# A change to a kernel

A Trainium2 kernel in raw Bass. Each change is traced through the code before it is run; then its result is given, and at the end why.

## The inputs

From the reference program:

~~~python
kernel_name = 'mk_flamingo_gated_d2_seqx_r4_afc3c6'
~~~

The reference program's inputs, by name, type and shape:

~~~text
x: float32 [32, 100, 256]
ctx_768: float32 [32, 361, 192]
mask_BxS2_bk0: bool [32, 361]
g_xattn: float32 [2]
g_ffn: float32 [2]
L0_xattn_Wq: float32 [256, 512]
L0_xattn_Wk: float32 [192, 512]
L0_xattn_Wv: float32 [192, 512]
L0_xattn_Wo: float32 [512, 256]
L0_xattn_bo: float32 [256]
L0_ffn_moe_router: float32 [256, 8]
L0_ffn_moe_w13: float32 [8, 256, 1024]
L0_ffn_moe_w2: float32 [8, 512, 256]
L1_xattn_ln_x_g: float32 [192]
L1_xattn_ln_x_b: float32 [192]
L1_xattn_ln_l_g: float32 [256]
L1_xattn_ln_l_b: float32 [256]
L1_xattn_qn_g: float32 [64]
L1_xattn_kn_g: float32 [64]
L1_xattn_Wq: float32 [256, 256]
L1_xattn_Wkv: float32 [512, 192]
L1_xattn_Wlkv: float32 [512, 256]
L1_xattn_Wo: float32 [256, 256]
L1_xattn_bo: float32 [256]
L1_ffn_Wg: float32 [16, 256]
L1_ffn_W1: float32 [16, 256, 256]
L1_ffn_b1: float32 [16, 256]
L1_ffn_W2: float32 [16, 256, 256]
L1_ffn_b2: float32 [16, 256]
L1_ffn_W3: float32 [16, 256, 256]
L1_ffn_b3: float32 [16, 256]
~~~

## The kernel

This version passes the check below. Parts that the changes do not touch are left out, as marked.

~~~python
from contextlib import ExitStack
import numpy as np
import concourse.bass as bass
from concourse import mybir
F32 = mybir.dt.float32
I32 = mybir.dt.int32
U32 = mybir.dt.uint32
U8 = mybir.dt.uint8
ALU = mybir.AluOpType
ACT = mybir.ActivationFunctionType
AX = mybir.AxisListType.X
B, N, D = 32, 100, 256
# ... lines 13 to 33 left out
class Lane:
# ... lines 35 to 42 left out
    def wait(self, eng, rnd, event):
# ... lines 44 to 47 left out
        eng.wait_ge(self.sem, value)
class Group:
# ... lines 50 to 54 left out
    def wait(self, eng, rnd, event):
        self.of[event].wait(eng, rnd, event)
def settle(eng, c):
    eng.sem_inc(c["settled"], 1)
def emit(steps, name, eng, base):
    for engine, off, fn in steps:
        if engine == name:
            fn(eng, base + off)
def run_rounds(name, eng, prologue, iteration, epilogue, rounds, unroll, head, tail):
    emit(prologue, name, eng, 0)
    for i in range(head):
        emit(iteration(i, i), name, eng, i)
    assert (rounds - head - tail) % unroll == 0
    bodies = [iteration(None, head + j) for j in range(unroll)]
    if any(e == name for body in bodies for e, _, _ in body):
        with eng.Fori(head, rounds - tail - unroll + 1, unroll) as i:
            for j, body in enumerate(bodies):
                emit(body, name, eng, i + j)
    for i in range(rounds - tail, rounds):
        emit(iteration(i, i), name, eng, i)
    emit(epilogue, name, eng, rounds)
# ... lines 76 to 115 left out
def load_expert_weights(eng, a, c, n):
    w = c["expert_w"]
    if n == 0:
        w13 = w[:, 0:E0 * 2 * 2 * F0].rearrange("p (e k f) -> p e k f", e=E0, k=2)
        w2 = w[:, E0 * 4 * F0:E0 * 4 * F0 + E0 * 4 * D].rearrange("p (e k d) -> p e k d", e=E0, k=4)
        for e in range(E0):
            eng.dma_start(w13[:, e], a["L0_ffn_moe_w13"][e].rearrange("(k p) f -> p k f", p=P)).then_inc(c["x0_ready"].sem, 16)
            eng.dma_start(w2[:, e], a["L0_ffn_moe_w2"][e].rearrange("(k p) d -> p k d", p=P)).then_inc(c["x0_ready"].sem, 16)
# ... lines 124 to 126 left out
    for e in range(E1):
        eng.dma_start(w13[:, e, :, 0:F1], a["L1_ffn_W1T"][e].rearrange("(k p) f -> p k f", p=P)).then_inc(c["x1_ready"].sem, 16)
        eng.dma_start(w13[:, e, :, F1:2 * F1], a["L1_ffn_W3T"][e].rearrange("(k p) f -> p k f", p=P)).then_inc(c["x1_ready"].sem, 16)
        eng.dma_start(w2[:, e], a["L1_ffn_W2T"][e].rearrange("(k p) d -> p k d", p=P)).then_inc(c["x1_ready"].sem, 16)
    return 3 * E1
def setup(nc, maker, a, dram, c):
    stack = ExitStack()
    with stack:
# ... lines 135 to 140 left out
        st = lane("setup_stores", ["s"], 16)
        w_ready = c["w_ready"]
        with nc.Block() as block:
# ... lines 144 to 194 left out
            def _(s):
                pool.wait(s, 0, "i")
                for n in range(2):
# ... lines 198 to 200 left out
                    for at in range(0, blocks, P):
                        m = min(P, blocks - at)
                        s.dma_start(full[at:at + m], empty[0:m].rearrange("p r c -> p (r c)")).then_inc(st.sem, 16)
                        st.seen += 1
                    s.dma_start(dram[f"xn{n}"][TOKENS:TOKENS + SPARE], zero[:, :]).then_inc(st.sem, 16)
                    s.dma_start(dram[f"acc{n}"][TOKENS:TOKENS + SPARE], zero[:, :]).then_inc(st.sem, 16)
                    st.seen += 2
                s.wait_ge(w_ready.sem, 16 * c["w_loads"])
                act.post(s.activation(c["tg"][:, :], c["gates"][:, :], ACT.Tanh), "tg")
                s.wait_ge(st.sem, 16 * st.seen)
def attention(nc, maker, a, dram, c, layer):
    L0 = layer == 0
# ... lines 213 to 223 left out
    with stack:
# ... lines 225 to 232 left out
        st = sb("st" + L, [N, 6])
# ... lines 234 to 334 left out
        def free_bank(eng, b, par, use):
# ... lines 336 to 346 left out
            (P_act if owner[prev] == "act" else P_dve).wait(eng, back, prev)
# ... lines 348 to 373 left out
        def p_norm0(steps, off, par):
            def add(e, fn):
                steps.append((e, off, fn))
            layer_norm(add, x[:, par, :], xn[:, par, :], st, mv, rstd, N_dve, N_pool,
# ... lines 378 to 433 left out
        def p_norm1(steps, off, par):
# ... lines 435 to 464 left out
            layer_norm(add, x[:, par, :], xn[:, par, :], st, mv, rstd, N_dve, N_pool,
                       ("stat", "mv", "ve", "rstd", "xn"), lambda v, b: ld_x.wait(v, b, "x"))
            layer_norm(add, xn[:, par, :], xl[:, par, :], st, mv, rstd, N_dve, N_pool,
# ... lines 468 to 516 left out
        def p_rms(steps, off, par, part):
            r, n, last = (slice(0, 3), 3, "kv1") if part == "A" else (slice(3, 5), 2, "kv3")
            qk = kv[:, par, r, 0:I1]
            def ac(s, b):
                P_act.wait(s, b, last)
                P_dve.wait(s, b - 1, "ss" + part)
                P_act.post(s.activation(sq[:, r, :], qk, ACT.Square), "sq" + part)
            def d1(v, b):
                P_act.wait(v, b, "sq" + part)
                P_dve.post(v.tensor_reduce(ss[:, r, :], sq[:, r, :].rearrange("p j (h d) -> p j h d", h=H1), AX, ALU.add),
                           "ss" + part)
            def g1(g, b):
                P_dve.wait(g, b, "ss" + part)
                settle(g, c)
                P_pool.post(g.tensor_scalar(rk[:, r, :], ss[:, r, :], 1.0 / DH, RMS_EPS ** 2, ALU.mult, ALU.max), "ms" + part)
                P_pool.wait(g, b, "ms" + part)
                P_pool.post(g.tensor_tensor(rk[:, r, :], rk[:, r, :], neghalf[0:CH, 0:1].unsqueeze(2).to_broadcast([CH, n, H1]),
                                            ALU.pow), "rk" + part)
            def d2(v, b):
                P_pool.wait(v, b, "rk" + part)
                rows = qk.rearrange("p j (h d) -> p j h d", h=H1)
                scale = rk[:, r, :].unsqueeze(3).to_broadcast([CH, n, H1, DH])
                P_dve.post(v.tensor_tensor(rows, rows, scale, ALU.mult), "kn" + part)
# ... lines 540 to 808 left out
        def load_c(steps, off, par):
            def sp(s, b):
                if L0:
                    P_pe.wait(s, b - 2, "v2")
                    ld_c.wait(s, b - 1, "c")
                    settle(s, c)
                    s.dma_start(cT[:, par, :, 0:S], a["ctxT"][b].rearrange("(k p) s -> p k s", p=CK)).then_inc(ld_c.sem, 16)
                    return
                P_pe.wait(s, b - 2, "ct1")
                settle(s, c)
                N_pool.wait(s, b - 2, "mb")
                ld_c.wait(s, b - 1, "m")
                settle(s, c)
                rows = a["ctx_768"][b]
                s.dma_start(ctx[:, par, 0:2, :], rows[0:2 * CH].rearrange("(j p) c -> p j c", p=CH)).then_inc(ld_c.sem, 16)
                s.dma_start(ctx[0:S - 2 * CH, par, 2, :], rows[2 * CH:S]).then_inc(ld_c.sem, 16)
                s.dma_start(m8[:, par, :], a["mask"][b].partition_broadcast(N)).then_inc(ld_c.sem, 16)
            steps.append(("sp", off, sp))
        WEIGH = 4
        def project(steps, off, par, part):
            for f, *args in ([[(p_xt0,), (p_k0, 0), (p_k0, 1)], [(p_q0,)], [(p_bias,), (p_k0, 2), (p_k0, 3), (p_v0, 0)],
                              [(p_v0, 1), (p_v0, 2)]] if L0 else
                             [[(p_t1,), (p_qkv1, 0), (p_qkv1, 1), (p_qkv1, 2), (p_rms, "A"), (p_qkv1, 3), (p_qkv1, 4),
                               (p_rms, "B"), (p_bias,)]])[part]:
                f(steps, off, par, *args)
        p_norm = p_norm0 if L0 else p_norm1
        def prologue():
            steps = []
            for b in range(3):
                load_x(steps, b, b % 2)
                load_c(steps, b, b % 2)
            p_norm(steps, 0, 0)
            for part in range(pairs if L0 else 1):
                project(steps, 0, 0, part)
            if L0:
                x_scores(steps, 0, 0, 0)
            p_norm(steps, 1, 1)
            return steps
        def iteration(i, par):
            par %= 2
            nxt, nx2, nx3 = (i is None or i + k < B for k in (1, 2, 3))
            prv, pr2 = (i is None or i >= k for k in (1, 2))
            steps = []
            def last(fn):
                if prv:
                    fn(steps, -1, 1 - par)
            def scores(p):
                if p < pairs:
                    x_scores(steps, 0, par, p)
                elif nxt:
                    x_scores(steps, 1, 1 - par, 0)
            def values(p):
                if p >= 0:
                    x_values(steps, 0, par, p)
                elif prv:
                    x_values(steps, -1, 1 - par, pairs - 1)
            if nx3:
                load_x(steps, 3, 1 - par)
            if L0:
                for p in range(pairs):
                    x_norm(steps, 0, par, p)
                    if nxt:
                        project(steps, 1, 1 - par, p)
                    if p == 1:
                        last(y_out)
                    if p == 3:
                        last(y_transpose)
                    scores(p + 1)
                    if p == 3:
                        last(y_route)
                    values(p - 1)
                    x_transpose(steps, 0, par, p)
                    if p == 2 and nx2:
                        p_norm(steps, 2, par)
                last(y_dispatch)
            else:
                def made(ok, fn, off, half, *args):
                    got = []
                    if ok:
                        fn(got, off, half, *args)
                    return {e: [x for x in got if x[0] == e] for e in ("pe", "dve", "act", "pool")}
                s0, s1 = (made(True, x_scores, 0, par, p) for p in range(2))
                n0, n1 = (made(True, x_norm, 0, par, p) for p in range(2))
                t0, t1 = (made(True, x_transpose, 0, par, p) for p in range(2))
                v0, v1 = made(True, x_values, 0, par, 0), made(prv, x_values, -1, 1 - par, 1)
                tr = made(nxt, p_t1, 1, 1 - par)
                q, kv0, kv1, kv2, kv3 = (made(nxt, p_qkv1, 1, 1 - par, j) for j in range(nch + 1))
                ra, rb = (made(nxt, p_rms, 1, 1 - par, part) for part in "AB")
                xbias, kt = made(nxt, p_bias, 1, 1 - par), made(True, p_qkt1, 0, par)
                norm = made(nx2, p_norm, 2, par)
                yo, yt, yr = (made(prv, fn, -1, 1 - par) for fn in (y_out, y_transpose, y_route))
                yw, yd = (made(pr2, fn, -2, par) for fn in (y_route, y_dispatch))
                for stage in (v1, tr, yd, kt, yo, s0, q, kv0, s1, yt, kv1, yr, t0, kv2, kv3, v0, t1):
                    steps += stage["pe"]
                for stage in (v1, tr, kt, q, s0, kv0, yt, s1, kv1, yr, ra, t0, kv2, kv3, rb, v0, t1):
                    steps += stage["act"]
                nd, rad, rbd, yod = norm["dve"], ra["dve"], rb["dve"], yo["dve"]
                route, weigh = yr["dve"][:-WEIGH], yw["dve"][-WEIGH:]
                def with_route(part, each):
                    for st in part:
                        steps.append(st)
                        steps.extend(route[:each])
                        del route[:each]
# ... lines 912 to 927 stand in the diff
            return steps
        def epilogue():
            steps = []
            last = (B - 1) % 2
            x_values(steps, -1, last, pairs - 1)
            if not L0:
                before = []
                y_route(before, -2, 1 - last)
                steps += [x for x in before if x[0] == "dve"][-WEIGH:]
                y_dispatch(steps, -2, 1 - last)
            for f in (y_out, y_store, y_transpose, y_route, y_dispatch):
                f(steps, -1, last)
            return steps
        def rounds(name, eng):
            run_rounds(name, eng, prologue(), iteration, epilogue(), B, 2, 4, 4)
        with nc.Block() as block:
            @block.sync
            def _(s):
                init.wait(s, 0, "i")
                rounds("sp", s)
                s.wait_ge(st_x.sem, B * 32)
            @block.scalar
            def _(s):
                init.wait(s, 0, "i")
                rounds("act", s)
            @block.vector
            def _(v):
                v.memset(qz[:, :, :, :], 0.0)
                v.memset(prob[:, :, :], 0.0)
                for e in range(experts_n):
                    v.memset(c["base"][:, e:e + 1], float(e * REGION))
                if L0:
                    v.memset(cT[:, :, :, :], 0.0)
                else:
                    v.memset(ctx[:, :, :, :], 0.0)
                    v.memset(mb[:, :, 0:N], 0.0)
                    v.memset(mb[:, :, N:CH], NEG)
                    v.memset(mb[:, :, CH + S:K1], NEG)
                    v.memset(gmax[:, :], -1.0)
                    v.tensor_scalar(c["token"][:, :], c["token"][:, :], float(-TOKENS), None, ALU.add)
                init.post(v.memset((vv if L0 else kv)[:, :, :, :], 0.0), "i")
                init.wait(v, 0, "i")
                rounds("dve", v)
            @block.tensor
            def _(t):
                init.wait(t, 0, "i")
                rounds("pe", t)
            @block.gpsimd
            def _(g):
                init.wait(g, 0, "i")
                rounds("pool", g)
                g.wait_ge(st_s.sem, B * topk * 16)
        for g in (N_dve, N_pool, P_dve, P_act, P_pool, P_pe, X_pool, Y_pe, Y_dve, Y_act, Y_pool, X_pe, X_dve, X_act):
            for l in g.lanes if isinstance(g, Group) else [g]:
                assert l.seen % len(l.events) == 0, l.events
def experts(nc, maker, a, dram, c, layer):
    L0 = layer == 0
    L = str(layer)
    E, topk, F = (E0, TOP0, F0) if L0 else (E1, TOP1, F1)
    NT = most_tiles(E, topk)
    table, acc, xn_rows = dram[f"table{layer}"], dram[f"acc{layer}"], dram[f"xn{layer}"]
    ident = c["ident"]
    w = c["expert_w"]
    w13 = w[:, 0:E * 4 * F].rearrange("p (e k f) -> p e k f", e=E, k=2)
    w2 = w[:, E * 4 * F:E * 4 * F + E * (F // P) * D].rearrange("p (e k d) -> p e k d", e=E, k=F // P)
    KF = F // P
    LOOK = 3
    NTX = NT + LOOK + 1
    RING = 8
    stack = ExitStack()
    with stack:
        sb, ps, lane = maker(stack)
        psX = ps("psX" + L, [P, 512])
        psG = ps("psG" + L, [P, 2, 512])
        psU = ps("psU" + L, [P, 2, 512])
        psH = ps("psH" + L, [P, 512])
        psD = ps("psD" + L, [P, 2, 512])
        slots = sb("slots" + L, [P, RING, 2], I32)
        slot_w = slots[:, :, 1].bitcast(F32)
        xg = sb("xg" + L, [P, 4, D])
# ... lines 1008 to 1034 left out
        def slots_loaded(eng, j, r):
            eng.wait_ge(ld_s[r % 4], (j - r % 4) * 4 + 16)
# ... lines 1037 to 1062 left out
        def up(steps, off, r, part):
            pst, lan = ((psG, pe_g), (psU, pe_u))[part]
            def t1(t, j):
                act_xt.wait(t, j, "xt")
                if L0:
                    (act_g if part == 0 else dve_h).wait(t, j - 2, "g" if part == 0 else "h")
                else:
                    dve_h.wait(t, j - 2, "pre")
                e = expert["up"]
                for k in range(2):
                    mm = t.matmul(pst[:, r % 2, :], xT[:, r % 2, k, :], w13[:, bass.ds(e, 1), k, part * 512:(part + 1) * 512],
                                  start=k == 0, stop=k == 1)
                lan.post(mm, "gu"[part])
            steps.append(("pe", off, t1))
            if L0 and part == 0:
                def a1(s, j):
                    pe_g.wait(s, j, "g")
                    dve_h.wait(s, j - 2, "h")
                    act_g.post(s.activation(gate[:, r % 2, :], psG[:, r % 2, :], ACT.Silu), "g")
                steps.append(("act", off, a1))
            elif L0:
                def d1(v, j):
                    pe_u.wait(v, j, "u")
                    act_g.wait(v, j, "g")
                    pe_th.wait(v, j - 2, "th")
                    dve_h.post(v.tensor_tensor(hid[:, r % 2, :], psU[:, r % 2, :], gate[:, r % 2, :], ALU.mult), "h")
                steps.append(("dve", off, d1))
            else:
                def d0(v, j):
                    e = v.value_load(tile_e[0:1, bass.ds(j, 1)], min_val=0, max_val=E - 1)
                    pe_g.wait(v, j, "g")
                    dve_h.post(v.tensor_tensor(pre[:, r % 2, :], psG[:, r % 2, :],
                                               bias[:, bass.ds(e, 1), 0:2, :].rearrange("p e k f -> p (e k f)"), ALU.add), "pre")
                def a1(s, j):
                    dve_h.wait(s, j, "pre")
                    act_g.post(s.activation(gate[:, r % 2, :], pre[:, r % 2, 0:F], ACT.Silu), "g")
                def d1(v, j):
                    act_g.wait(v, j, "g")
                    pe_th.wait(v, j - 2, "th")
                    dve_h.post(v.tensor_tensor(hid[:, r % 2, :], pre[:, r % 2, F:2 * F], gate[:, r % 2, :], ALU.mult), "h")
                steps += [("dve", off, d0), ("act", off, a1), ("dve", off, d1)]
        def th(steps, off, r):
            def t1(t, j):
                dve_h.wait(t, j, "h")
                act_h.wait(t, j - 1, "h")
                for k in range(KF):
                    mm = t.transpose(psH[:, k * P:(k + 1) * P], hid[:, r % 2, k * P:(k + 1) * P], ident[:, :])
                pe_th.post(mm, "th")
            def a1(s, j):
                pe_th.wait(s, j, "th")
                pe_o.wait(s, j - 2, "o")
                act_h.post(s.activation(hT[:, r % 2, :, :], psH[:, 0:F].rearrange("p (k n) -> p k n", k=KF), ACT.Copy), "h")
            steps += [("pe", off, t1), ("act", off, a1)]
        def down(steps, off, r):
            def t1(t, j):
                act_h.wait(t, j, "h")
                dve_y.wait(t, j - 2, "y" if L0 else "yb")
                e = expert["down"]
                for k in range(KF):
                    mm = t.matmul(psD[:, r % 2, 0:D], hT[:, r % 2, k, :], w2[:, bass.ds(e, 1), k, :], start=k == 0, stop=k == KF - 1)
                pe_o.post(mm, "o")
            def d1(v, j):
                src = psD[:, r % 2, 0:D]
                if L0:
                    pe_o.wait(v, j, "o")
                if not L0:
                    e = v.value_load(tile_e[0:1, bass.ds(j, 1)], min_val=0, max_val=E - 1)
                    pe_o.wait(v, j, "o")
                    dve_y.post(v.tensor_tensor(yb[:, r % 2, :], src, bias[:, bass.ds(e, 1), 2, :].rearrange("p e f -> p (e f)"),
                                               ALU.add), "yb")
                    dve_y.wait(v, j, "yb")
                    src = yb[:, r % 2, :]
                sc.wait(v, j - 2, "s")
                dve_y.post(v.tensor_scalar(y[:, r % 2, :], src, slot_w[:, r:r + 1], None, ALU.mult), "y")
            def po(g, j):
                dve_y.wait(g, j, "y")
                sc.wait(g, j - 1, "s")
                settle(g, c)
                g.indirect_dma_start(acc, bass.IndirectOffsetOnAxis(slots[:, r, 0:1].bitcast(U32), 0), y[:, r % 2, :], None,
                                     compute_op=ALU.add).then_inc(sc.sem, 16)
            steps += [("pe", off, t1), ("dve", off, d1), ("pool", off, po)]
        def prologue():
            steps = []
            gather(steps, 0, 0)
            gather(steps, 1, 1)
            gather(steps, 2, 2)
            tx(steps, 0, 0)
            which(steps, 0, "up")
# ... lines 1151 to 1156 stand in the diff
                got = []
                if ok:
                    fn(got, off, (r + off) % RING, *args)
                return {e: [x for x in got if x[0] == e] for e in ("pe", "dve", "act", "pool")}
            nxt, prv, old = i is None or i + 1 < NT, i is None or i > 0, i is None or i > 1
            ga, x = made(True, gather, LOOK), made(nxt, tx, 1)
            u0, u1 = made(nxt, up, 1, 0), made(nxt and L0, up, 1, 1)
            h, d = made(prv, th, -1), made(old, down, -2)
            steps = []
            if old:
                which(steps, -2, "down")
# ... lines 1168 to 1174 stand in the diff
            steps = []
            which(steps, -2, "down")
            down(steps, -2, (NT - 2) % RING)
            th(steps, -1, (NT - 1) % RING)
# ... lines 1179 to 1187 stand in the diff
                setup_p.post(g.iota(jj[:, :], [[1, NTX]], base=0, channel_multiplier=0, allow_small_or_imprecise_dtypes=True), "j")
                rounds("pool", g)
                g.wait_ge(sc.sem, 16 * NT)
                g.wait_ge(ga.sem, 16 * (NT + LOOK))
            @block.vector
            def _(v):
                def seq(ins, name):
                    setup_d.post(ins, name)
                    setup_d.wait(v, 0, name)
                base = c["base"][0:1, 0:E]
                for e in range(E):
                    ins = v.tensor_scalar(f[:, 0, e:e + 1], base[:, e:e + 1], float(P - 1 - e * REGION), None, ALU.add)
                seq(ins, "n")
                seq(v.tensor_copy(fi[:, 0, :], f[:, 0, :]), "i")
                seq(v.tensor_scalar(fi[:, 1, :], fi[:, 0, :], 7, None, ALU.arith_shift_right), "sh")
                seq(v.tensor_copy(f[:, 1, :], fi[:, 1, :]), "f")
                seq(v.tensor_copy(f[:, 2, 0:1], f[:, 1, 0:1]), "cum")
                for e in range(1, E):
                    v.tensor_tensor(f[:, 2, e:e + 1], f[:, 2, e - 1:e], f[:, 1, e:e + 1], ALU.add).then_inc(cum.sem, 1)
                    v.wait_ge(cum.sem, e)
                setup_p.wait(v, 0, "j")
                seq(v.tensor_tensor(ge[:, :, :], jj[:, :].unsqueeze(2).to_broadcast([1, NTX, E]),
                                    f[:, 2, :].unsqueeze(1).to_broadcast([1, NTX, E]), ALU.is_ge), "ge")
                seq(v.tensor_reduce(tf[:, 0, :], ge[:, :, :], AX, ALU.add), "e")
                seq(v.tensor_tensor(ge[:, :, :], ge[:, :, :], f[:, 1, :].unsqueeze(1).to_broadcast([1, NTX, E]), ALU.mult), "tb")
                seq(v.tensor_reduce(tf[:, 1, :], ge[:, :, :], AX, ALU.add), "tbs")
                seq(v.tensor_tensor(tf[:, 2, :], jj[:, :], tf[:, 1, :], ALU.subtract), "tr")
                seq(v.tensor_scalar(tf[:, 2, :], tf[:, 2, :], float(P), None, ALU.mult), "tr2")
                seq(v.scalar_tensor_tensor(tf[:, 1, :], tf[:, 0, :], float(REGION), tf[:, 2, :], ALU.mult, ALU.add), "row")
                v.tensor_copy(tile_r[:, :], tf[:, 1, :])
                seq(v.tensor_scalar(tile_e[:, :], tf[:, 0, :], float(E - 1), None, ALU.min), "done")
                if not L0:
                    v.wait_ge(ld_b.sem, 16 * 3)
                rounds("dve", v)
            @block.sync
            def _(s):
                if not L0:
                    for k, n in enumerate(("b1", "b3", "b2")):
                        s.dma_start(bias[:, :, k, :], a[f"L1_ffn_{n}"].partition_broadcast(P)).then_inc(ld_b.sem, 16)
                setup_d.wait(s, 0, "done")
                def load(j, r):
                    sc.wait(s, j - RING, "s")
                    settle(s, c)
                    if not isinstance(j, int) or j >= 4:
                        slots_loaded(s, j - 4, r)
                    settle(s, c)
                    row = s.value_load(tile_r[0:1, bass.ds(j, 1)], min_val=0, max_val=table.shape[0] - P)
                    s.dma_start(slots[:, r, :], table[bass.ds(row, P), :]).then_inc(ld_s[r % 4], 16)
                total = NT + LOOK
                first = RING + total % RING
                for j in range(first):
                    load(j, j % RING)
                with s.Fori(first, total - RING + 1, RING) as j:
                    for k in range(RING):
                        load(j + k, (first + k) % RING)
            @block.scalar
            def _(s):
                rounds("act", s)
            @block.tensor
            def _(t):
                t.wait_ge(c[f"x{layer}_ready"].sem, 16 * c[f"n_w{layer}"])
                setup_d.wait(t, 0, "done")
                rounds("pe", t)
_SAME = ["x", "ctx_768", "g_xattn", "g_ffn", "L0_xattn_Wq", "L0_xattn_Wk", "L0_xattn_Wv", "L0_xattn_Wo", "L0_xattn_bo",
         "L0_ffn_moe_router", "L0_ffn_moe_w13", "L0_ffn_moe_w2", "L1_xattn_ln_x_g", "L1_xattn_ln_x_b",
         "L1_xattn_ln_l_g", "L1_xattn_ln_l_b", "L1_xattn_qn_g", "L1_xattn_kn_g", "L1_xattn_bo",
         "L1_ffn_b1", "L1_ffn_b2", "L1_ffn_b3"]
def kernel(**inputs):
    import numpy as _np
    import concourse.bacc as _bacc
    from concourse import mybir as _mybir
    from concourse.bass_utils import run_bass_kernel_spmd as _run
    i = {k: _np.asarray(v) for k, v in inputs.items()}
    laid = {n: i[n] for n in _SAME}
    laid["ctxT"] = i["ctx_768"].transpose(0, 2, 1)
    laid["mask"] = i["mask_BxS2_bk0"]
    for n in ("L1_xattn_Wq", "L1_xattn_Wkv", "L1_xattn_Wlkv", "L1_xattn_Wo", "L1_ffn_Wg"):
        laid[n + "T"] = i[n].T
    for n in ("L1_ffn_W1", "L1_ffn_W2", "L1_ffn_W3"):
        laid[n + "T"] = i[n].transpose(0, 2, 1)
    laid = {n: _np.ascontiguousarray(v) for n, v in laid.items()}
    nc = _bacc.Bacc("TRN2", target_bir_lowering=False, num_devices=1)
    args = {n: nc.dram_tensor(f"in_{n}", v.shape, _mybir.dt.from_np(v.dtype), kind="ExternalInput").ap()
# ... lines 1271 to 1275 left out
~~~

## The check

Each version is built for the chip and then run in the instruction-level simulator with its race detector on. The run must end, and the outputs must be finite and agree with the reference within bounds. A version can fail by a data race, a semaphore race, a deadlock, NaN or inf, wrong values, a read of memory that it has not written, or a refusal by the build. The simulator fills memory that was never written with NaN and refuses most reads of bytes that still belong to an earlier tile.

## Change 1, to the kernel above

~~~diff
--- before.py
+++ after.py
@@ -912,16 +912,18 @@
                 for part in (weigh, yd["dve"], nd[:2], yod[:2], s0["dve"], yod[2:], nd[2:3], n0["dve"], nd[3:4], s1["dve"],
                              nd[4:6], n1["dve"], rad[:1]):
                     steps += part
-                with_route(nd[6:], 3)
-                with_route(rad[1:] + rbd[:1], 5)
+                with_route(nd[6:], 8)
+                with_route(rad[1:] + rbd[:1], 0)
                 steps += route
                 steps += rbd[1:]
                 ng = norm["pool"]
                 for part in (ng[:1], yo["pool"], n0["pool"], ng[1:3], n1["pool"], ra["pool"], rb["pool"], xbias["pool"],
                              ng[3:], yd["pool"]):
                     steps += part
+            if nx3 and not L0:
+                load_c(steps, 3, 1 - par)
             last(y_store)
-            if nx3:
+            if nx3 and L0:
                 load_c(steps, 3, 1 - par)
             if i == B - 4:
                 steps.append(("sp", 0, lambda s, b: c.update({f"n_w{layer}": load_expert_weights(s, a, c, layer)})))
@@ -1151,6 +1153,8 @@
             up(steps, 0, 0, 0)
             if L0:
                 up(steps, 0, 0, 1)
+            else:
+                steps.remove(next(st for st in reversed(steps) if st[0] == "act"))
             return steps
         def iteration(i, r):
             def made(ok, fn, off, *args):
@@ -1168,7 +1172,8 @@
             if nxt:
                 which(steps, 1, "up")
             steps += [st for part in (x, d, h, u0, u1) for st in part["pe"]]
-            steps += [st for part in (x, h, u0) for st in part["act"]]
+            silu = u0 if L0 else made(True, up, 0, 0)
+            steps += [st for part in ((x, h, silu) if L0 else (x, silu, h)) for st in part["act"]]
             steps += [st for part in (d, u0, u1) for st in part["dve"]] + ga["pool"] + d["pool"]
             return steps
         def epilogue():
@@ -1179,9 +1184,9 @@
             which(steps, -1, "down")
             down(steps, -1, (NT - 1) % RING)
             return steps
-        head = 4 + (NT - 4) % RING
+        head = 4 + (NT - 5) % RING
         def rounds(name, eng):
-            run_rounds(name, eng, prologue(), iteration, epilogue(), NT, RING, head, 0)
+            run_rounds(name, eng, prologue(), iteration, epilogue(), NT, RING, head, 1)
         with nc.Block() as block:
             @block.gpsimd
             def _(g):
~~~

### Trace

1. The hunks in order.
 - Attention, L1 DVE order: `with_route(nd[6:], 3)` becomes 8, and the call over `rad[1:] + rbd[:1]` goes from 5 to 0. Queue order alone changes; lanes N_dve, P_dve and Y_dve are touched.
 - Attention, SP order: in L1 `load_c` now comes before `last(y_store)`; L0 keeps its order. This touches ctx, m8, ld_c and st_x.
 - Experts prologue, L1: the last "act" step is removed.
 - Experts iteration: `silu = u0 if L0 else made(True, up, 0, 0)`, with the L1 ACT order x, silu, h. This touches gate, pre and act_g.
 - Experts rounds: `head = 4 + (NT - 5) % RING` and tail 1, for both layers.

2. Route interleave. `steps.extend(route[:each])` with each = 0 extends by nothing and deletes nothing, and `steps += route` then emits any rest. So no route step is lost or duplicated, and route order is kept. The first three route steps stay directly behind nd[6]; the next five move forward.

3. Can a moved route step spoil a lane count? Printed RMS steps post to P_dve ("ssA", "knA", "ssB"), and layer_norm is handed N_dve. The route belongs to the Y stages, and the code names a separate Y_dve lane. Each stage's own order is unchanged, so counts of those lanes do not see the interleave. The bodies of y_route are left out.

4. Can a moved route step block DVE before something it needs? The PE list has `yr` after `yt, kv1` and before `t0, kv2, kv3`; the ACT list has `yr` before `ra` and `rb`. So the PE and ACT parts of the route do not stand behind the RMS activations. The dangerous case is a route step that needs Pool work: `yd["pool"]` stands behind `rb["pool"]`, whose g1 waits for "ssB" from `rbd[:1]`, and the moved route steps precede `rbd[:1]`. A route step waiting on that same trip's dispatch would close a cycle. The dispatch there is of round i-2 on half `par`, while the route is of round i-1 on half 1-par, and the Pool list takes no `yr["pool"]`. No printed line contains such a wait; the body that would decide it is left out, so this remains a residual risk.

5. RMS steps behind the moved route: `rad[1:]` is d2 of part A, waiting "rkA"; `rbd[:1]` is d1 of part B, waiting "sqB". Both keep their waits and the order ssA, knA, ssB, knB. Their waits, not adjacency, protect sq, ss and rk.

6. SP order in L1. Trip i issues load_c for b = i+3, which waits `P_pe.wait(s, b - 2, "ct1")` and `N_pool.wait(s, b - 2, "mb")`, both of round i+1. The stages `tr` (off 1) and `xbias` (off 1) sit in trip i itself. Could those need the y_store now behind load_c? That store is of round i-1, and y_out of round i-1 also runs in trip i. A later y_out reusing its source runs in trip i+1 or after, so it comes after load_c's conditions. Pool places `ng[3:]`, which posts mb, ahead of `yd`, so a dispatch that waited for a store would also not block mb. No backward edge appears; y_store's body is left out.

7. Did load_c rely on y_store's waits? It writes ctx after "ct1" of b-2 and m8 after "mb" of b-2, and orders ld_c by `ld_c.wait(s, b - 1, "m")`. Those waits are inside load_c and move with it. Each ld_c increment of 16 still follows the full count of the earlier round. At i = 28, `nx3` is true (31 < 32), so load_c(31) is issued before the weight loads as before; trips 29 to 31 have none.

8. Prologue removal. L1 steps after `up(steps, 0, 0, 0)` end with pe t1, dve d0, act a1, dve d1. The reversed search meets a1 of tile 0, not the tx step. `remove` compares tuples holding a distinct closure, so it takes exactly that entry. DVE d1(0) still waits act_g(0), now supplied by trip 0.

9. `made(True, up, 0, 0)` calls `up(got, 0, r % RING, 0)`: offset 0, part 0. Only its act entry is used; t1 of that copy is never emitted, so `expert["up"]` is not misread. Silu posts are tiles 0..NT-1, once each.

10. First trips, L1. ACT: xt(0); trip 0: xt(1), g(0); trip 1: xt(2), g(1), h(0); trip 2: xt(3), g(2), h(1). DVE: pre(0), h(0); trip 0: pre(1), h(1); trip 1: pre(2), h(2); trip 2: y(0), pre(3), h(3). PE: trip 0: x(1), up(1); trip 1: x(2), th(0), up(2); trip 2: x(3), down(0), th(1), up(3). DVE h(1) in trip 0 holds until ACT trip 1 makes g(1), which needs xt(2), which needs PE x(2), standing ahead of th(0). Then th(0) uses h(0), supplied by g(0). It drains.

11. Middle trip i. ACT g(i) needs pre(i), from DVE trip i-1 behind h(i-1), which needs g(i-1) from ACT trip i-1 and th(i-3). pre(i) needs PE up(i) in trip i-1, behind down(i-3) and th(i-2). th(i-2) needs h(i-2), from g(i-2) of ACT trip i-2; down(i-3) needs act h(i-3) of ACT trip i-2. ACT h(i-1), now behind g(i), feeds down(i-1) only in PE trip i+1 and th(i) there. All edges point backward, so there is no cycle.

12. Buffer reuse. gate[r%2] is overwritten by g(j) after `dve_h.wait(s, j, "pre")`; pre(j) follows h(j-1) and h(j-2) on VectorE, whose queue is strict FIFO by the Trainium skill's VectorE-related engine notes, and the lane count for pre(j) includes their completed posts. pre[r%2] is rewritten by pre(j+2) after h(j), which waited for g(j), so the delayed ACT read is closed. hid keeps `pe_th.wait(v, j - 2, "th")`. psG is freed by "pre", unaffected by Silu's delay; psX and psH keep their waits, so no bank pair loses an order.

13. Rounds. NT - head - 1 = (NT - 5) - (NT - 5) % 8, divisible by 8, so the assertion holds. The smallest head is 4; down's j-2 in the loop is i-4, hence 0 at least. Ring slots use head + j and i modulo 8, continuous into the tail.

14. Last trip, i = NT-1, is now concrete: nxt is false, so tx(NT) and up(NT) vanish. Who waited for them? The epilogue needs nothing of tile NT: it runs down(NT-2), th(NT-1) and down(NT-1). L1 gets g(NT-1) here, then ACT h(NT-2), and h(NT-1) in the epilogue. L0 made g(NT-1) in trip NT-2. Gathers still run to NT+2, so `g.wait_ge(ga.sem, 16 * (NT + LOOK))` is met; gather's body is left out, but a four-slot xg would need tile NT-2, which is transposed. `which(-2, "down")` sets its register value inside the tail trip.

15. Weighing: no certain fault was found. The riskiest access is Silu's late write of gate, closed by `dve_h.wait(s, j, "pre")`; the riskiest order is the earlier route, whose body is left out. The forecast is a pass, with a deadlock in attention as the main alternative.

Verdict before the run: it passes the check (chance of passing: 79 in 100).

### Result

The version passed the check.

## Why change 1 passed

A near version deadlocked:

~~~text
DeadlockException: Deadlock detected!
simulate(): machine quiescent with 5 timeline(s) still parked — deadlock:
  The program has branches, so an instruction said to be still to come may never run.
  Core 0: DVE is stuck at I-12901 (EventSemaphore, just before kernel.py:1104): act_g1 (Sem194) is 115 and must be >= 116. Everything found on this core that adds to it has run; ACT I-13655 (Activation, kernel.py:1100) is the last in program order.
  Core 0: PE is stuck at I-15008 (EventSemaphore, just after kernel.py:1124): barrier_Pool_Activation_PE_DVE_SP_release (Sem97) is 0 and must be >= 1. PL I-15015 (EventSemaphore) would add 4, but comes 10 instructions after I-11906, where PL is stuck.
[cut]
~~~

From that version to this one:

~~~diff
--- before.py
+++ after.py
@@ -1185,7 +1185,7 @@
             down(steps, -1, (NT - 1) % RING)
             return steps
-        head = 4 + (NT - 4) % RING
+        head = 4 + (NT - 5) % RING
         def rounds(name, eng):
-            run_rounds(name, eng, prologue(), iteration, epilogue(), NT, RING, head, 0)
+            run_rounds(name, eng, prologue(), iteration, epilogue(), NT, RING, head, 1)
         with nc.Block() as block:
             @block.gpsimd
~~~

The delicate place is the last experts trip in layer 1. Silu moved to its own trip, `silu = u0 if L0 else made(True, up, 0, 0)`, and the prologue's copy is removed, so ACT posts `act_g` for tiles 0 to NT-1: NT posts in all. DVE still takes `d0` and `d1` from `u0`, one tile ahead. If the last trip runs inside the loop, `i` is None, `nxt` is true, and DVE gets `d1` for tile NT, whose `act_g.wait(v, j, "g")` needs post NT+1. Nobody makes it.

The near version (tail 0) shows this. DVE stops with `act_g1` at 115 needing 116, and everything that adds to it has run. So NT is likely 115. PE waits only at a closing barrier.

With tail 1 the last trip has a concrete `i`; `i + 1 < NT` is false, `u0` is empty, and DVE's last wait is for tile NT-1. Taking NT as 115, head is 4 + 110 % 8 = 10, and 115 - 10 - 1 = 104 = 13 × 8, so the assertion holds. The kernel before the change also ran `up` for tile NT, but its ACT part came from the same `u0`, so the surplus wait had its post. The rule, that a wait with no remaining increment never ends, comes from the message; the counts come from the code.

The trace in hindsight. The forecast was right. Steps 9 and 14 decided it: Silu is posted for 0 to NT-1, and tx(NT) and up(NT) vanish in the last trip. Step 14 asked who waited for the vanished work, but did not state the converse: had up(NT) stayed, its DVE `d1` would hang. Step 13's division holds with the likely NT of 115: 104 is divisible by 8. Step 2 is false for trip 30 of attention in layer 1: there `nx2` is false, so `nd` is empty, `with_route(nd[6:], 8)` places no route step, and the call with 0 leaves the whole route behind `rbd[:1]`, where before the change up to five of its steps stood ahead of it; step 4 weighed only a route that comes earlier. Step 4 left open whether an earlier route step waits on that trip's dispatch, and step 6 left out y_store's body; the passing run settles both for the simulator, which ended without deadlock. Steps 3 and 14 also leaned on left-out bodies, y_route and gather. Behaviour on a chip was not run.

To carry over. When one engine's part of a software-pipelined stage moves to a later trip, count its posts and the other engines' waits at the last trip, and check whether that trip runs in the loop, where `i` is None and guards such as `nxt` stay true.
